# A change to a kernel

A Trainium2 kernel in raw Bass. Each change is traced through the code before it is run; then its result is given, and at the end why.

## The inputs

The reference program's inputs, by name, type and shape:

~~~text
x: float32 [4, 256, 256]
ctx_1024: float32 [4, 256, 128]
g_xattn: float32 [1]
g_ffn: float32 [1]
L0_xattn_in_proj_w: float32 [256, 128]
L0_xattn_conv_w: float32 [256, 4]
L0_xattn_conv_b: float32 [256]
L0_xattn_x_proj_w: float32 [40, 256]
L0_xattn_dt_proj_w: float32 [256, 8]
L0_xattn_dt_proj_b: float32 [256]
L0_xattn_A_log: float32 [256, 16]
L0_xattn_D: float32 [256]
L0_ffn_gate_w: float32 [256, 8]
L0_ffn_gate_b: float32 [8]
L0_ffn_expert_w: float32 [8, 256, 256]
L0_ffn_expert_b: float32 [8, 256]
~~~

## The kernel

This version passes the check below. Parts that the changes do not touch are left out, as marked.

~~~python
from contextlib import ExitStack
import concourse.bass as bass
from concourse import mybir
F32 = mybir.dt.float32
BF16 = mybir.dt.bfloat16
U32 = mybir.dt.uint32
ALU = mybir.AluOpType
ACT = mybir.ActivationFunctionType
P = 128
NB = 4
L = 256
DC = 4
DI = 256
DM = 128
NS = 16
DR = 8
NE = 8
H = DI // P
STRIP = 32
NJ = P // STRIP
GC = P // NS
NK = STRIP // GC
SB = H * NK
STEPS = NB * SB
NT = L // P
XD = DR + 2 * P
BANK = 512
JB = BANK // L
NU = NJ // JB
PARTS = 3
EPS = 1e-5
RESET = 1.0e30
A_LEAST = 1e-27
PAIR = 2
UNITS = NT * NE
WORK = 2
PE_AHEAD = 2
ACT_AHEAD = 2
DA_RING = 4
DU_RING = 3
RING = 7
DIRECT = 2
SUM_LAG = 2
COLS = {}
_at = 0
for _name, _n in (("conv_w", H * DC), ("conv_b", H), ("dt_b", H), ("a_log", H * NK * NJ), ("d", H), ("g", 2),
                  ("gate_b", NE), ("gate_w", 2 * NE), ("iota", NE), ("power", NB * H)):
    COLS[_name] = slice(_at, _at + _n)
    _at += _n
NCOLS = _at
FIRST = (("dt_lo", 0), ("b_rep", 0), ("dt0", 0), ("dt1", 0), ("c_rep", 0), ("dt_lo", 1), ("b_rep", 1))
PREPARE = (("dt_lo", -26), ("b_rep", -25), ("c_rep", -24), ("dt0", -22), ("dt1", -22), ("soft", -20), ("delta", -19),
           ("high", -18), ("rest", -17), ("mid", -12), ("low", -9))
PREPARE_1 = (("c_rep", 0), ("dt0", 0), ("dt1", 0), ("soft", 0), ("delta", 3), ("high", 4), ("rest", 5), ("mid", 7),
             ("low", 8))
Z_AT = (("z_exp", 6), ("z", 13))
FINISH = (("gate", 3), ("yt", 4), ("residual", 4), ("normalize", 6), ("xt", 7), ("logits", 9), ("choose", 9))
UNITS_FROM = 10
UNITS_IN = 13
FINISH_LAG = 4
AHEAD = (("yt", 3), ("residual", 1), ("normalize", 2), ("xt", 0), ("logits", 1), ("choose", 1))
def bank_of(b, unit):
    return NU * SB * (b + 1) + UNITS_FROM + unit * UNITS_IN // UNITS
def summed_late(b, tile):
    return bank_of(b, tile * NE + NE - 1) + FINISH_LAG >= NU * STEPS
def extra(b, unit):
    tile, e = divmod(unit, NE)
    late = summed_late(b, tile)
    return {NE // 2 - 1: [("fold_late" if late else "fold", b, tile)],
            NE - 1: [("combine" if late else "sum", b, tile)]}.get(e, [])
def schedule():
    banks = NU * SB
    last = NB * banks
    at = [[] for _ in range(last + 1)]
    for b in range(NB):
        for name, bank in Z_AT:
            at[banks * b + bank].append((name, b))
    for b in range(1, NB):
        for name, bank in PREPARE_1 if b == 1 else PREPARE:
            at[(0 if b == 1 else banks * b) + bank].append((name, b))
    left = []
    for b in range(NB - 1):
        for name, bank in FINISH:
            at[banks * (b + 1) + bank].append((name, b))
        for unit in range(UNITS):
            here = [("expert", b, unit)] + extra(b, unit)
            bank = bank_of(b, unit)
            if bank < last:
                at[bank] += here
            else:
                left += here
        for tile in range(NT):
            if not summed_late(b, tile):
                at[bank_of(b, tile * NE + NE - 1) + FINISH_LAG].append(("finish", b, tile))
    b = NB - 1
    tail = at[last]
    tail.append(("gate", b))
    for name, ahead in AHEAD:
        tail += left[:ahead] + [(name, b)]
        left = left[ahead:]
    tail += left
    for unit in range(UNITS):
        tail += [("expert", b, unit)] + extra(b, unit)
    return at
SCHEDULE = schedule()
def flamingo_block(nc, ctxt, inpt, xpt, dtwt, vecs, ident_in, pick_in, gather_in, direct_in, x_in, ew_in, eb_in, out):
    es = ExitStack()
    with es:
        def sb(name, shape, dt=F32):
            return es.enter_context(nc.sbuf_tensor(name, shape, dt))
        def pb(name, shape):
            return es.enter_context(nc.psum_tensor(name, shape, F32))
        def sem(name):
            return es.enter_context(nc.semaphore(name))
        turn = nc.dram_tensor("turn", (NB, PARTS, 2, H, P, L), BF16).ap()
        ctx = sb("ctx", [P, NB * L])
        w_in = sb("w_in", [P, DI])
        w_xp = sb("w_xp", [P, H, XD])
        w_dt = sb("w_dt", [DR, DI])
        vec = sb("vec", [P, NCOLS])
        ident = sb("ident", [P, P])
        spread = sb("spread", [PARTS * STRIP, NK, P], BF16)
        gather = sb("gather", [P, NK, STRIP])
        direct = sb("direct", [P, DIRECT, NJ, P])
        xs = sb("xs", [P, NB, H, L])
# ... lines 126 to 133 left out
        stats = sb("stats", [P, NB * H, 6])
# ... lines 135 to 140 left out
        eb_rest = sb("eb_rest", [P, NE * DI // P])
        eb_rows = sb("eb_rows", [P, NE * DI], BF16)
        ones = sb("ones", [P, P], BF16)
        conv = sb("conv", [P, H, NB * L])
        u = sb("u", [P, NB, H, L])
        dt_lo = sb("dt_lo", [DR, 2, L])
        b_rep = sb("b_rep", [P, 3, L])
        c_rep = sb("c_rep", [P, 3, L])
# ... lines 149 to 157 left out
        stack = sb("stack", [PARTS * STRIP, 2, 2, H * NJ, L], BF16)
        da = sb("da", [P, DA_RING, BANK])
        state = sb("state", [P, RING, NJ * L])
        yz = ctx[:, 0:H * L].rearrange("p (h l) -> p h l", h=H)
        skip = sb("skip", [P, H, P])
        x1 = sb("x1", [P, NB, NT, DI])
        stats2 = sb("stats2", [P, NB, NT, 6])
# ... lines 165 to 171 left out
        logits = sb("logits", [P, NT, NE])
# ... lines 173 to 179 left out
        delta_ps = pb("delta_ps", [P, 2, BANK])
        du_ps = pb("du_ps", [P, DU_RING, BANK])
        y_ps = pb("y_ps", [P, H, L])
        work = pb("work", [P, WORK, BANK])
        ld_ctx = [sem(f"ld_ctx{q}") for q in range(NB // PAIR)]
        ld_w, ld_xp, ld_vec, ld_sel, ld_x = sem("ld_w"), sem("ld_xp"), sem("ld_vec"), sem("ld_sel"), sem("ld_x")
        ld_direct = sem("ld_direct")
        ld_eb, ld_ew, eb_moved = sem("ld_eb"), sem("ld_ew"), sem("eb_moved")
        turned_out = [sem(f"turned_out{part}") for part in range(PARTS)]
        turned_in = [sem(f"turned_in{n}") for n in range(H + NB - 1)]
        stored = sem("stored")
        ones_made, eb_split, eb_cleared = sem("ones_made"), sem("eb_split"), sem("eb_cleared")
        z_vars, z_rstd, z_bias = sem("z_vars"), sem("z_rstd"), sem("z_bias")
        z_normed, z_exped, z_lned = sem("z_normed"), sem("z_exped"), sem("z_lned")
        z_sigmoid, z_gated = sem("z_sigmoid"), sem("z_gated")
        tanh_done, a_exped, a_made = sem("tanh_done"), sem("a_exped"), sem("a_made")
        in_ready, tap_done, conv_done = sem("in_ready"), sem("tap_done"), sem("conv_done")
        u_done = sem("u_done")
        sp_abs_done, sp_exped, sp_lned = sem("sp_abs_done"), sem("sp_exped"), sem("sp_lned")
        vals_done, high_done, rest_done, mid_done, low_done = (
            sem("vals_done"), sem("high_done"), sem("rest_done"), sem("mid_done"), sem("low_done"))
        work_ready = sem("work_ready")
# ... lines 202 to 208 left out
        masks_done, res_done = sem("masks_done"), sem("res_done")
        sum_step, experts_summed = sem("sum_step"), sem("experts_summed")
        dve_step, skip_made = sem("dve_step"), sem("skip_made")
        def in_bank(q, h):
            return (delta_ps[:, 0, :], delta_ps[:, 1, :], du_ps[:, 0, :], du_ps[:, 1, :])[q * H + h]
        def v(name, i=None):
            s = vec[:, COLS[name]]
            return s if i is None else s[:, i:i + 1]
# ... lines 217 to 219 left out
        def enlist(*item):
            order[item] = len(order)
        for task in all_tasks:
            kind, b = task[0], task[1]
            if kind in ("dt_lo", "b_rep", "c_rep", "dt0", "dt1"):
                enlist(kind, b)
            elif kind == "yt":
                for t in range(NT):
                    enlist("yt", b, t)
            elif kind == "xt":
# ... lines 230 to 235 left out
        def open_slot(pe, *item):
            k = order[item]
            if k >= WORK:
                pe.wait_ge(work_free[k % WORK], k // WORK)
            return work[:, k % WORK, 0:L]
        def await_slot(eng, *item):
            eng.wait_ge(work_ready, order[item] + 1)
            return work[:, order[item] % WORK, 0:L]
        def await_read(eng, *item):
            k = order[item]
            eng.wait_ge(work_free[k % WORK], k // WORK + 1)
        def free_of(*item):
            return work_free[order[item] % WORK]
        def halves_of(b):
            return [slice(h, h + 1) for h in range(H)] if b == 0 else [slice(0, H)]
        def parcels(b, n=None):
            return (0 if b == 0 else H + b - 1) + (len(halves_of(b)) if n is None else n + 1)
        def relu_of(b, t, first, end):
            return relus[:, (b * NT + t) % 2, first * DI:end * DI]
        block = es.enter_context(nc.Block())
        @block.sync
        def _(sp):
            sp.dma_start(w_in[:], inpt).then_inc(ld_w, 16)
            for q in range(NB // PAIR):
                cols = slice(q * PAIR * L, (q + 1) * PAIR * L)
                sp.dma_start(ctx[:, cols], ctxt[:, cols]).then_inc(ld_ctx[q], 16)
            sp.dma_start(w_xp[:], xpt).then_inc(ld_xp, 16)
            sp.dma_start(w_dt[:], dtwt).then_inc(ld_xp, 16)
            sp.dma_start(spread[:], pick_in).then_inc(ld_sel, 16)
            sp.dma_start(gather[:], gather_in).then_inc(ld_sel, 16)
            sp.dma_start(direct[:], direct_in).then_inc(ld_direct, 16)
            sp.dma_start(ident[:], ident_in).then_inc(ld_sel, 16)
            def turn_parts(b):
                if b >= 2:
                    sp.wait_ge(delta_ready, NU * SB * (b - 1))
                    sp.wait_ge(du_ready, NU * SB * (b - 1))
                for n, hs in enumerate(halves_of(b)):
                    for part, done in enumerate((high_done, mid_done, low_done)):
                        sp.wait_ge(done, parcels(b, n))
                        sp.dma_start(turn[b, part, :, hs].rearrange("v h p l -> p v h l"),
                                     parts[:, b % 2, part, :, hs]).then_inc(turned_out[part], 16)
                        if part:
                            gather_part(b, n, hs, part - 1)
                    gather_part(b, n, hs, PARTS - 1)
            def gather_part(b, n, hs, part):
                sp.wait_ge(turned_out[part], 16 * parcels(b, n))
                for which in range(2):
                    source = turn[b, part, which, hs].rearrange("h (j c) l -> c (h j) l", c=STRIP)
                    groups = slice(hs.start * NJ, hs.stop * NJ)
                    sp.dma_start(stack[part * STRIP:(part + 1) * STRIP, b % 2, which, groups],
                                 source).then_inc(turned_in[parcels(b, n) - 1], 16)
            def store(b, t):
                sp.wait_ge(res_done, b * NT + t + 1)
                sp.dma_start(out[b, t * P:(t + 1) * P, :], x1[:, b, t, :]).then_inc(stored, 16)
            turn_parts(0)
            sp.dma_start(ew[:], ew_in).then_inc(ld_ew, 16)
            sp.wait_ge(eb_split, 5)
            sp.wait_ge(eb_cleared, 1)
            for part in range(PARTS):
                sp.dma_start(eb_rows[part:part + 1, :], ebp[:, part, :]).then_inc(eb_moved, 16)
            for tasks in SCHEDULE:
                for task in tasks:
                    if task[0] == "low":
                        turn_parts(task[1])
                    if task[0] in ("combine", "finish"):
                        store(task[1], task[2])
            for arrived in turned_in:
                sp.wait_ge(arrived, 16 * PARTS * 2)
            sp.wait_ge(stored, 16 * NB * NT)
        @block.gpsimd
        def _(pool):
# ... lines 307 to 331 left out
            def low(b, n=0):
                hs = halves_of(b)[n]
                pool.wait_ge(mid_done, parcels(b, n))
                if b >= 2:
                    pool.wait_ge(turned_out[2], 16 * parcels(b - 2))
                nc.gpsimd.tensor_tensor(parts[:, b % 2, 2, :, hs], vals_rest[:, :, hs], parts[:, b % 2, 1, :, hs],
                                        ALU.subtract).then_inc(low_done, 1)
# ... lines 339 to 361 left out
            def fold(b, t):
                for e in (NE // 2 - 2, NE // 2 - 1):
                    await_read(pool, "expert", b, t * NE + e)
                nc.gpsimd.tensor_tensor(relu_of(b, t, 0, 2), relu_of(b, t, 0, 2), relu_of(b, t, 2, 4),
                                        ALU.add).then_inc(sum_step, 1)
# ... lines 367 to 383 left out
            def scale_states(i):
                b = i // SB
                pool.wait_ge(scanned, NU * (i + 1))
                c_wide = c_rep[:, b % 3, :].rearrange("p (a l) -> p a l", a=1).broadcast_to([P, NJ, L])
                strips = state[:, i % RING, :].rearrange("p (j l) -> p j l", j=NJ)
                nc.gpsimd.tensor_tensor(strips, strips, c_wide,
                                        ALU.mult).then_inc(scaled, 1)
# ... lines 391 to 402 left out
        @block.scalar
        def _(act):
            act.dma_start(vec[:], vecs).then_inc(ld_vec, 16)
            act.dma_start(xs[:], x_in.rearrange("b (h p) l -> p (b h) l", p=P)).then_inc(ld_x, 16)
            act.dma_start(eb[:], eb_in).then_inc(ld_eb, 16)
            nc.scalar.preload_act_table_set("silu_and_others")
            act.wait_ge(ld_vec, 16)
            nc.scalar.activation(tanh_g[:], v("g"), ACT.Tanh).then_inc(tanh_done, 1)
            for q in range(NB // PAIR):
                for h in range(H):
                    act.wait_ge(in_ready, H * q + h + 1)
                    nc.scalar.activation(conv[:, h, q * PAIR * L:(q + 1) * PAIR * L], in_bank(q, h), ACT.Identity,
                                         bias=v("conv_b", h), scale=v("conv_w", h * DC + DC - 1)).then_inc(tap_done, 1)
            def exp_delta(m):
                act.wait_ge(delta_ready, m + 1)
                if m >= DA_RING:
                    act.wait_ge(scanned, m - DA_RING + 1)
                for j in range(JB):
                    at = m % (NU * SB) * JB + j
                    cols = slice(j * L, (j + 1) * L)
                    ins = nc.scalar.activation(da[:, m % DA_RING, cols], delta_ps[:, m % 2, cols], ACT.Exp,
                                               scale=a_neg[:, at:at + 1])
                ins.then_inc(da_ready, 1)
            def activate_u(b):
                act.wait_ge(conv_done, H * (b // PAIR + 1))
                nc.scalar.activation(u[:, b], conv[:, :, b * L:(b + 1) * L], ACT.Silu).then_inc(u_done, 1)
            def exp_z(b):
                act.wait_ge(z_bias, 1)
                if b:
                    act.wait_ge(z_gated, b)
                if b >= 2:
                    act.wait_ge(yz_done, b - 1)
                for h in range(H):
                    t = b * H + h
                    ins = nc.scalar.activation(z_norm[:, h, :], xs[:, b, h, :], ACT.Identity, scale=rstd[:, t:t + 1],
                                               bias=neg_mean_rstd[:, t:t + 1])
                ins.then_inc(z_normed, 1)
                act.wait_ge(z_normed, b + 1)
                nc.scalar.activation(gate_z[:, b % 2], z_norm[:], ACT.Exp, scale=-1.0).then_inc(z_exped, 1)
                act.wait_ge(z_exped, b + 1)
                nc.scalar.activation(gate_z[:, b % 2], gate_z[:, b % 2], ACT.Ln, bias=1.0).then_inc(z_lned, 1)
                act.wait_ge(z_lned, b + 1)
                nc.scalar.activation(gate_z[:, b % 2], gate_z[:, b % 2], ACT.Exp, scale=-1.0).then_inc(z_sigmoid, 1)
            def copy_dt_lo(b):
                ps = await_slot(act, "dt_lo", b)
                nc.scalar.activation(dt_lo[:, b % 2, :], ps[0:DR, :], ACT.Copy).then_inc(free_of("dt_lo", b), 1)
            def copy_rep(name, rep, b):
                if b >= 3:
                    act.wait_ge(dbu_done, NU * SB * (b - 2))
                    act.wait_ge(scaled, SB * (b - 2))
                ps = await_slot(act, name, b)
                nc.scalar.activation(rep[:, b % 3, :], ps, ACT.Copy).then_inc(free_of(name, b), 1)
            def soften(h, b):
                ps = await_slot(act, f"dt{h}", b)
                if b:
                    act.wait_ge(vals_done, parcels(b - 1))
                nc.scalar.activation(sp_abs[:, h, :], ps, ACT.Abs, bias=v("dt_b", h)).then_inc(sp_abs_done, 1)
                nc.scalar.activation(sp_relu[:, h, :], ps, ACT.Relu, bias=v("dt_b", h)).then_inc(
                    free_of(f"dt{h}", b), 1)
            def soft(b):
                for n, hs in enumerate(halves_of(b)):
                    soften_exp(b, n, hs)
            def soften_exp(b, n, hs):
                act.wait_ge(sp_abs_done, H * b + hs.stop)
                nc.scalar.activation(sp_exp[:, hs], sp_abs[:, hs], ACT.Exp, scale=-1.0).then_inc(sp_exped, 1)
                act.wait_ge(sp_exped, parcels(b, n))
                nc.scalar.activation(sp_ln[:, hs], sp_exp[:, hs], ACT.Ln, bias=1.0).then_inc(sp_lned, 1)
            def high(b, n=0):
                hs = halves_of(b)[n]
                act.wait_ge(vals_done, parcels(b, n))
                if b >= 2:
                    act.wait_ge(turned_out[0], 16 * parcels(b - 2))
                nc.scalar.activation(parts[:, b % 2, 0, :, hs], vals[:, :, hs], ACT.Copy).then_inc(high_done, 1)
            def mid(b, n=0):
                hs = halves_of(b)[n]
                act.wait_ge(rest_done, parcels(b, n))
                if b >= 2:
                    act.wait_ge(turned_out[1], 16 * parcels(b - 2))
                nc.scalar.activation(parts[:, b % 2, 1, :, hs], vals_rest[:, :, hs], ACT.Copy).then_inc(mid_done, 1)
            def normalize(b):
                act.wait_ge(x1_bias, b + 1)
                for t in range(NT):
                    if b:
                        await_read(act, "xt", b - 1, t)
                    nc.scalar.activation(xn[:, t, :], x1[:, b, t, :], ACT.Identity, scale=rstd2[:, b, t:t + 1],
                                         bias=bias2[:, b, t:t + 1]).then_inc(xn_done, 1)
            def copy_xnt(b):
                for t in range(NT):
                    ps = await_slot(act, "xt", b, t)
                    nc.scalar.activation(xnt[:, b, t], ps.rearrange("p (k c) -> p k c", k=2), ACT.Copy).then_inc(
                        free_of("xt", b, t), 1)
# ... lines 494 to 499 left out
                ps = await_slot(act, "expert", b, unit)
                nc.scalar.activation(relus[:, tile % 2, e * DI:(e + 1) * DI], ps, ACT.Relu,
                                     scale=mask[:, b, unit // NE, e:e + 1]).then_inc(free_of("expert", b, unit), 1)
            run = {"z_exp": exp_z, "dt_lo": copy_dt_lo,
                   "b_rep": lambda b: copy_rep("b_rep", b_rep, b), "c_rep": lambda b: copy_rep("c_rep", c_rep, b),
                   "dt0": lambda b: soften(0, b), "dt1": lambda b: soften(1, b), "soft": soft, "high": high,
                   "mid": mid, "normalize": normalize, "xt": copy_xnt, "expert": expert}
            activate_u(0)
            activate_u(1)
            run["dt_lo"](0)
            run["b_rep"](0)
            act.wait_ge(ld_sel, 48)
            for h in range(H):
                nc.scalar.activation(skip[:, h, :], ident[:], ACT.Copy, scale=v("d", h)).then_inc(skip_made, 1)
            activate_u(2)
            activate_u(3)
            nc.scalar.preload_act_table_set("natural_log_exp_and_others")
            nc.scalar.activation(a_exp[:], v("a_log"), ACT.Exp).then_inc(a_exped, 1)
            for n, hs in enumerate(halves_of(0)):
                run[f"dt{n}"](0)
                soften_exp(0, n, hs)
            for name in ("c_rep",):
                run[name](0)
            act.wait_ge(a_made, 1)
            high(0, 0)
            run["dt_lo"](1)
            mid(0, 0)
            high(0, 1)
            exp_delta(0)
            run["b_rep"](1)
            mid(0, 1)
            for m in range(1, ACT_AHEAD):
                exp_delta(m)
            for i in range(STEPS):
                for n in range(NU):
                    if NU * i + n + ACT_AHEAD < NU * STEPS:
# ... lines 536 to 543 left out
        def _(dve):
            steps = [0]
            def link(ins):
                steps[0] += 1
                ins.then_inc(dve_step, 1)
                dve.wait_ge(dve_step, steps[0])
            def convolve(q):
                cols = slice(q * PAIR * L, (q + 1) * PAIR * L)
                step_of = [0] * H
                for lag in range(1, DC):
                    for h in range(H):
                        ps = in_bank(q, h).rearrange("p (b l) -> p b l", b=PAIR)
                        acc = conv[:, h, cols].rearrange("p (b l) -> p b l", b=PAIR)
                        if lag == 1:
                            dve.wait_ge(tap_done, H * q + h + 1)
                        else:
                            dve.wait_ge(dve_step, step_of[h])
                        ins = nc.vector.scalar_tensor_tensor(
                            out=acc[:, :, lag:], in0=ps[:, :, :L - lag], scalar=v("conv_w", h * DC + DC - 1 - lag),
                            in1=acc[:, :, lag:], op0=ALU.mult, op1=ALU.add)
                        if lag < DC - 1:
                            steps[0] += 1
                            step_of[h] = steps[0]
                            ins.then_inc(dve_step, 1)
                        else:
                            ins.then_inc(conv_done, 1)
            def gate_of_z(b):
                dve.wait_ge(z_sigmoid, b + 1)
                nc.vector.tensor_tensor(gate_z[:, b % 2], z_norm[:], gate_z[:, b % 2], ALU.mult).then_inc(z_gated, 1)
            def delta(b):
                for n, hs in enumerate(halves_of(b)):
                    dve.wait_ge(sp_exped, parcels(b, n))
                    link(nc.vector.tensor_scalar(sp_rest[:, hs], sp_exp[:, hs], 1.0, -1.0, ALU.add, ALU.add))
                    link(nc.vector.tensor_tensor(sp_fix[:, hs], sp_exp[:, hs], sp_rest[:, hs], ALU.subtract))
                    dve.wait_ge(sp_lned, parcels(b, n))
                    link(nc.vector.tensor_tensor(sp_rest[:, hs], sp_ln[:, hs], sp_fix[:, hs], ALU.add))
                    if b:
                        dve.wait_ge(rest_done, parcels(b - 1))
                    if b == 1:
                        dve.wait_ge(delta_ready, NU * DIRECT)
                    link(nc.vector.tensor_tensor(vals[:, 0, hs], sp_relu[:, hs], sp_rest[:, hs], ALU.add))
                    dve.wait_ge(u_done, b + 1)
                    link(nc.vector.tensor_tensor(vals[:, 1, hs], vals[:, 0, hs], u[:, b, hs], ALU.mult))
                    nc.vector.memset(vals[:, 0, hs, 0:1], RESET).then_inc(vals_done, 1)
            def make_dbu(m):
                b = m // (NU * SB)
                dve.wait_ge(du_ready, m + 1)
                if m % (NU * SB) == 0:
                    await_read(dve, "b_rep", b)
                b_wide = b_rep[:, b % 3, :].rearrange("p (a l) -> p a l", a=1).broadcast_to([P, JB, L])
                bank = du_ps[:, m % DU_RING, :].rearrange("p (j l) -> p j l", j=JB)
                nc.vector.tensor_tensor(bank, bank, b_wide, ALU.mult).then_inc(dbu_done, 1)
# ... lines 596 to 604 left out
            def gate(b):
                dve.wait_ge(summed, (b + 1) * SB)
                dve.wait_ge(z_gated, b + 1)
                nc.vector.tensor_tensor(yz[:], y_ps[:], gate_z[:, b % 2], ALU.mult).then_inc(yz_done, 1)
# ... lines 609 to 633 left out
            def fold_late(b, t):
                for e in (NE // 2 - 2, NE // 2 - 1):
                    await_read(dve, "expert", b, t * NE + e)
                link(nc.vector.tensor_tensor(relu_of(b, t, 0, 2), relu_of(b, t, 0, 2), relu_of(b, t, 2, 4), ALU.add))
            def finish(b, t):
                dve.wait_ge(experts_summed, b * NT + t + 1)
                nc.vector.scalar_tensor_tensor(out=x1[:, b, t, :], in0=relu_of(b, t, 0, 1),
                                               scalar=half_tanh[:, 0:1], in1=x1[:, b, t, :], op0=ALU.mult,
                                               op1=ALU.add).then_inc(res_done, 1)
            def combine(b, t):
                def relu(first, end):
                    return relu_of(b, t, first, end)
                def onto_x1(e):
                    return nc.vector.scalar_tensor_tensor(out=x1[:, b, t, :], in0=relu(e, e + 1),
                                                          scalar=half_tanh[:, 0:1], in1=x1[:, b, t, :],
                                                          op0=ALU.mult, op1=ALU.add)
# ... lines 650 to 655 left out
                link(onto_x1(0))
                await_read(dve, "expert", b, t * NE + NE - 1)
                onto_x1(NE - 1).then_inc(res_done, 1)
            run = {"z": gate_of_z, "delta": delta, "gate": gate, "residual": residual,
                   "choose": choose, "fold_late": fold_late, "finish": finish, "combine": combine}
            convolve(0)
            convolve(1)
            dve.wait_ge(ld_x, 16)
            for t in range(NB * H):
                last = nc.vector.bn_stats(stats[:, t, :], xs[:, t // H, t % H, :])
            link(last)
            for t in range(NB * H):
                last = nc.vector.bn_aggr(moments[:, t, :], stats[:, t, :])
            link(last)
# ... lines 670 to 672 left out
            nc.vector.tensor_scalar(a_neg[:], a_exp[:], A_LEAST, -1.0, ALU.max, ALU.mult).then_inc(a_made, 1)
            dve.wait_ge(tanh_done, 1)
            link(nc.vector.tensor_scalar(half_tanh[:], tanh_g[:, 1:2], 0.5, None, ALU.mult))
            delta(0)
            make_dbu(0)
            for i in range(STEPS):
                for n in range(NU):
                    if NU * i + n + 1 < NU * STEPS:
                        make_dbu(NU * i + n + 1)
# ... lines 682 to 694 left out
                    run[task[0]](*task[1:])
        @block.tensor
        def _(pe):
            pe.wait_ge(ld_w, 16)
            for q in range(NB // PAIR):
                pe.wait_ge(ld_ctx[q], 16)
                for h in range(H):
                    nc.tensor.matmul(in_bank(q, h), w_in[:, h * P:(h + 1) * P],
                                     ctx[:, q * PAIR * L:(q + 1) * PAIR * L], start=True,
                                     stop=True).then_inc(in_ready, 1)
            def project_u(name, cols, b):
                pe.wait_ge(u_done, b + 1)
                ps = open_slot(pe, name, b)
                for h in range(H):
                    ins = nc.tensor.matmul(ps[0:cols.stop - cols.start, :], w_xp[:, h, cols], u[:, b, h, :],
                                           start=(h == 0), stop=(h == H - 1))
                ins.then_inc(work_ready, 1)
            def project_dt(h, b):
                await_read(pe, "dt_lo", b)
                ps = open_slot(pe, f"dt{h}", b)
                nc.tensor.matmul(ps, w_dt[:, h * P:(h + 1) * P], dt_lo[:, b % 2, :], start=True,
                                 stop=True).then_inc(work_ready, 1)
# ... lines 717 to 728 left out
            def spread_unit(m):
                b = m // (NU * SB)
                if m == 0:
                    pe.wait_ge(ld_direct, 16)
                    pe.wait_ge(conv_done, H * NB // PAIR)
                    pe.wait_ge(vals_done, 1)
                if m == NU * DIRECT:
                    pe.wait_ge(ld_sel, 48)
# ... lines 737 to 796 left out
            run = {"dt_lo": lambda b: project_u("dt_lo", slice(0, DR), b),
                   "b_rep": lambda b: project_u("b_rep", slice(DR, DR + P), b),
                   "c_rep": lambda b: project_u("c_rep", slice(DR + P, DR + 2 * P), b),
                   "dt0": lambda b: project_dt(0, b), "dt1": lambda b: project_dt(1, b),
                   "yt": turn_y, "xt": turn_xn, "logits": choose, "expert": expert}
            pe.wait_ge(ld_xp, 32)
            for name, b in FIRST:
                run[name](b)
# ... lines 805 to 820 left out
def kernel(x, ctx_1024, g_xattn, g_ffn, L0_xattn_in_proj_w, L0_xattn_conv_w, L0_xattn_conv_b, L0_xattn_x_proj_w,
# ... lines 822 to 827 left out
    def halves(a):
        a = np.asarray(a).reshape(H, P, -1)
        return a.transpose(1, 0, 2).reshape(P, -1)
    def rows(a):
        return np.broadcast_to(np.asarray(a).reshape(1, -1), (P, np.asarray(a).size))
    a_log = np.asarray(L0_xattn_A_log).reshape(H, NJ, NK, GC, NS).transpose(3, 4, 0, 2, 1).reshape(P, H * NK * NJ)
    vecs = np.concatenate([
        halves(L0_xattn_conv_w), halves(L0_xattn_conv_b), halves(L0_xattn_dt_proj_b), a_log, halves(L0_xattn_D),
        rows(g_xattn), rows(g_ffn), rows(L0_ffn_gate_b), halves(L0_ffn_gate_w),
        rows(np.arange(NE, dtype=np.float32)), rows(np.full(NB * H, -0.5, np.float32))], axis=1)
    choice = np.zeros((STRIP, NK, GC, NS), np.float32)
# ... lines 839 to 843 left out
    xp = np.concatenate([xp[:DR], np.tile(xp[DR:DR + NS], (GC, 1)), np.tile(xp[DR + NS:], (GC, 1))], axis=0)
    arrays = {
        "ctxt": np.asarray(ctx_1024).transpose(2, 0, 1).reshape(DM, NB * L),
        "inpt": np.asarray(L0_xattn_in_proj_w).T,
        "xpt": xp.T.reshape(H, P, XD).transpose(1, 0, 2),
        "dtwt": np.asarray(L0_xattn_dt_proj_w).T,
        "vecs": vecs,
        "ident_in": np.eye(P, dtype=np.float32),
        "pick_in": np.tile(choice, (PARTS, 1, 1)).astype(ml_dtypes.bfloat16),
# ... lines 853 to 861 left out
    aps = {k: nc.dram_tensor(k, a.shape, mybir.dt.from_np(a.dtype), kind="ExternalInput").ap()
           for k, a in arrays.items()}
    out = nc.dram_tensor("out", (NB, L, DI), F32, kind="ExternalOutput").ap()
# ... lines 865 to 867 left out
~~~

## The check

Each version is built for the chip and then run in the instruction-level simulator with its race detector on. The run must end, and the outputs must be finite and agree with the reference within bounds. A version can fail by a data race, a semaphore race, a deadlock, NaN or inf, wrong values, a read of memory that it has not written, or a refusal by the build. The simulator fills memory that was never written with NaN and refuses most reads of bytes that still belong to an earlier tile.

## Change 1, to the kernel above

~~~diff
--- before.py
+++ after.py
@@ -39,20 +39,22 @@
 DA_RING = 4
 DU_RING = 3
 RING = 7
-DIRECT = 2
+DIRECT = 3
 SUM_LAG = 2
+WARM = 34
 COLS = {}
 _at = 0
-for _name, _n in (("conv_w", H * DC), ("conv_b", H), ("dt_b", H), ("a_log", H * NK * NJ), ("d", H), ("g", 2),
+for _name, _n in (("conv_b", H), ("dt_b", H), ("a_log", H * NK * NJ), ("d", H), ("g", 2),
                   ("gate_b", NE), ("gate_w", 2 * NE), ("iota", NE), ("power", NB * H)):
     COLS[_name] = slice(_at, _at + _n)
     _at += _n
 NCOLS = _at
-FIRST = (("dt_lo", 0), ("b_rep", 0), ("dt0", 0), ("dt1", 0), ("c_rep", 0), ("dt_lo", 1), ("b_rep", 1))
-PREPARE = (("dt_lo", -26), ("b_rep", -25), ("c_rep", -24), ("dt0", -22), ("dt1", -22), ("soft", -20), ("delta", -19),
-           ("high", -18), ("rest", -17), ("mid", -12), ("low", -9))
-PREPARE_1 = (("c_rep", 0), ("dt0", 0), ("dt1", 0), ("soft", 0), ("delta", 3), ("high", 4), ("rest", 5), ("mid", 7),
-             ("low", 8))
+FIRST = (("dt_lo", 0), ("dt0", 0), ("dt1", 0), ("b_rep", 0))
+PREPARE = (("dt_lo", -20), ("b_rep", -19), ("c_rep", -18), ("dt0", -18), ("dt1", -18), ("soft", -16), ("delta", -15),
+           ("high", -14), ("rest", -13), ("mid", -10), ("low", -8))
+PREPARE_1 = (("dt_lo", 3), ("b_rep", 3), ("c_rep", 4), ("dt0", 4), ("dt1", 4), ("soft", 5), ("delta", 6), ("high", 7),
+             ("rest", 7), ("mid", 9), ("low", 9))
+INPUT = {1: ((0, 0), 1, 2), 2: ((6, 7), 8, 9), 3: ((10, 11), 12, 13)}
 Z_AT = (("z_exp", 6), ("z", 13))
 FINISH = (("gate", 3), ("yt", 4), ("residual", 4), ("normalize", 6), ("xt", 7), ("logits", 9), ("choose", 9))
 UNITS_FROM = 10
@@ -75,6 +77,12 @@
     for b in range(NB):
         for name, bank in Z_AT:
             at[banks * b + bank].append((name, b))
+    at[0].append(("c_rep", 0))
+    for b, (halves, sigmoid, activate) in INPUT.items():
+        for h, bank in enumerate(halves):
+            at[bank].append(("in", b, h))
+        at[sigmoid].append(("sigmoid", b))
+        at[activate].append(("u", b))
     for b in range(1, NB):
         for name, bank in PREPARE_1 if b == 1 else PREPARE:
             at[(0 if b == 1 else banks * b) + bank].append((name, b))
@@ -103,7 +111,7 @@
         tail += [("expert", b, unit)] + extra(b, unit)
     return at
 SCHEDULE = schedule()
-def flamingo_block(nc, ctxt, inpt, xpt, dtwt, vecs, ident_in, pick_in, gather_in, direct_in, x_in, ew_in, eb_in, out):
+def flamingo_block(nc, ctxt, inpt, xpt, dtwt, vecs, ident_in, pick_in, gather_in, direct_in, x_in, ew_in, eb_in, taps_in, out):
     es = ExitStack()
     with es:
         def sb(name, shape, dt=F32):
@@ -115,6 +123,8 @@
         turn = nc.dram_tensor("turn", (NB, PARTS, 2, H, P, L), BF16).ap()
         ctx = sb("ctx", [P, NB * L])
         w_in = sb("w_in", [P, DI])
+        taps = sb("taps", [P, DC, DI])
+        w_tap = sb("w_tap", [P, DC, DI])
         w_xp = sb("w_xp", [P, H, XD])
         w_dt = sb("w_dt", [DR, DI])
         vec = sb("vec", [P, NCOLS])
@@ -141,7 +151,8 @@
         eb_rest = sb("eb_rest", [P, NE * DI // P])
         eb_rows = sb("eb_rows", [P, NE * DI], BF16)
         ones = sb("ones", [P, P], BF16)
-        conv = sb("conv", [P, H, NB * L])
+        minus_cb = sb("minus_cb", [P, H])
+        sig = sb("sig", [P, H, L])
         u = sb("u", [P, NB, H, L])
         dt_lo = sb("dt_lo", [DR, 2, L])
         b_rep = sb("b_rep", [P, 3, L])
@@ -158,7 +169,7 @@
         stack = sb("stack", [PARTS * STRIP, 2, 2, H * NJ, L], BF16)
         da = sb("da", [P, DA_RING, BANK])
         state = sb("state", [P, RING, NJ * L])
-        yz = ctx[:, 0:H * L].rearrange("p (h l) -> p h l", h=H)
+        yz = sb("yz", [P, H, L])
         skip = sb("skip", [P, H, P])
         x1 = sb("x1", [P, NB, NT, DI])
         stats2 = sb("stats2", [P, NB, NT, 6])
@@ -181,8 +192,9 @@
         du_ps = pb("du_ps", [P, DU_RING, BANK])
         y_ps = pb("y_ps", [P, H, L])
         work = pb("work", [P, WORK, BANK])
-        ld_ctx = [sem(f"ld_ctx{q}") for q in range(NB // PAIR)]
-        ld_w, ld_xp, ld_vec, ld_sel, ld_x = sem("ld_w"), sem("ld_xp"), sem("ld_vec"), sem("ld_sel"), sem("ld_x")
+        ld_ctx = [sem(f"ld_ctx{q}") for q in range(2)]
+        ld_taps = [sem(f"ld_taps{tap}") for tap in range(DC)]
+        ld_w, ld_xp, ld_vec, ld_sel, ld_x = sem("ld_w"), sem("ld_xp"), sem("ld_vec"), sem("ld_sel"), [sem(f"ld_x{q}") for q in range(2)]
         ld_direct = sem("ld_direct")
         ld_eb, ld_ew, eb_moved = sem("ld_eb"), sem("ld_ew"), sem("eb_moved")
         turned_out = [sem(f"turned_out{part}") for part in range(PARTS)]
@@ -193,8 +205,8 @@
         z_normed, z_exped, z_lned = sem("z_normed"), sem("z_exped"), sem("z_lned")
         z_sigmoid, z_gated = sem("z_sigmoid"), sem("z_gated")
         tanh_done, a_exped, a_made = sem("tanh_done"), sem("a_exped"), sem("a_made")
-        in_ready, tap_done, conv_done = sem("in_ready"), sem("tap_done"), sem("conv_done")
-        u_done = sem("u_done")
+        tap_scaled, in_ready, u_first, u_done = sem("tap_scaled"), sem("in_ready"), sem("u_first"), sem("u_done")
+        cb_made, sig_exped, sig_lned, sig_done = sem("cb_made"), sem("sig_exped"), sem("sig_lned"), sem("sig_done")
         sp_abs_done, sp_exped, sp_lned = sem("sp_abs_done"), sem("sp_exped"), sem("sp_lned")
         vals_done, high_done, rest_done, mid_done, low_done = (
             sem("vals_done"), sem("high_done"), sem("rest_done"), sem("mid_done"), sem("low_done"))
@@ -209,8 +221,11 @@
         masks_done, res_done = sem("masks_done"), sem("res_done")
         sum_step, experts_summed = sem("sum_step"), sem("experts_summed")
         dve_step, skip_made = sem("dve_step"), sem("skip_made")
-        def in_bank(q, h):
-            return (delta_ps[:, 0, :], delta_ps[:, 1, :], du_ps[:, 0, :], du_ps[:, 1, :])[q * H + h]
+        def await_u(eng, b):
+            if b:
+                eng.wait_ge(u_done, H * b)
+            else:
+                eng.wait_ge(u_first, H)
         def v(name, i=None):
             s = vec[:, COLS[name]]
             return s if i is None else s[:, i:i + 1]
@@ -223,6 +238,8 @@
             kind, b = task[0], task[1]
             if kind in ("dt_lo", "b_rep", "c_rep", "dt0", "dt1"):
                 enlist(kind, b)
+            elif kind == "in":
+                enlist(*task)
             elif kind == "yt":
                 for t in range(NT):
                     enlist("yt", b, t)
@@ -256,14 +273,16 @@
         @block.sync
         def _(sp):
             sp.dma_start(w_in[:], inpt).then_inc(ld_w, 16)
-            for q in range(NB // PAIR):
-                cols = slice(q * PAIR * L, (q + 1) * PAIR * L)
-                sp.dma_start(ctx[:, cols], ctxt[:, cols]).then_inc(ld_ctx[q], 16)
+            for tap in reversed(range(DC)):
+                sp.dma_start(taps[:, tap, :], taps_in[tap:tap + 1, :].broadcast_to([P, DI])).then_inc(ld_taps[tap], 16)
+                if tap == DC - 1:
+                    sp.dma_start(ctx[:, 0:L], ctxt[:, 0:L]).then_inc(ld_ctx[0], 16)
             sp.dma_start(w_xp[:], xpt).then_inc(ld_xp, 16)
             sp.dma_start(w_dt[:], dtwt).then_inc(ld_xp, 16)
+            sp.dma_start(direct[:], direct_in).then_inc(ld_direct, 16)
+            sp.dma_start(ctx[:, L:], ctxt[:, L:]).then_inc(ld_ctx[1], 16)
             sp.dma_start(spread[:], pick_in).then_inc(ld_sel, 16)
             sp.dma_start(gather[:], gather_in).then_inc(ld_sel, 16)
-            sp.dma_start(direct[:], direct_in).then_inc(ld_direct, 16)
             sp.dma_start(ident[:], ident_in).then_inc(ld_sel, 16)
             def turn_parts(b):
                 if b >= 2:
@@ -384,6 +403,8 @@
             def scale_states(i):
                 b = i // SB
                 pool.wait_ge(scanned, NU * (i + 1))
+                if i % SB == 0:
+                    await_read(pool, "c_rep", b)
                 c_wide = c_rep[:, b % 3, :].rearrange("p (a l) -> p a l", a=1).broadcast_to([P, NJ, L])
                 strips = state[:, i % RING, :].rearrange("p (j l) -> p j l", j=NJ)
                 nc.gpsimd.tensor_tensor(strips, strips, c_wide,
@@ -403,16 +424,13 @@
         @block.scalar
         def _(act):
             act.dma_start(vec[:], vecs).then_inc(ld_vec, 16)
-            act.dma_start(xs[:], x_in.rearrange("b (h p) l -> p (b h) l", p=P)).then_inc(ld_x, 16)
+            for q in range(2):
+                pair = slice(q * PAIR, (q + 1) * PAIR)
+                act.dma_start(xs[:, pair], x_in[pair].rearrange("b (h p) l -> p (b h) l", p=P)).then_inc(ld_x[q], 16)
             act.dma_start(eb[:], eb_in).then_inc(ld_eb, 16)
             nc.scalar.preload_act_table_set("silu_and_others")
             act.wait_ge(ld_vec, 16)
             nc.scalar.activation(tanh_g[:], v("g"), ACT.Tanh).then_inc(tanh_done, 1)
-            for q in range(NB // PAIR):
-                for h in range(H):
-                    act.wait_ge(in_ready, H * q + h + 1)
-                    nc.scalar.activation(conv[:, h, q * PAIR * L:(q + 1) * PAIR * L], in_bank(q, h), ACT.Identity,
-                                         bias=v("conv_b", h), scale=v("conv_w", h * DC + DC - 1)).then_inc(tap_done, 1)
             def exp_delta(m):
                 act.wait_ge(delta_ready, m + 1)
                 if m >= DA_RING:
@@ -423,9 +441,24 @@
                     ins = nc.scalar.activation(da[:, m % DA_RING, cols], delta_ps[:, m % 2, cols], ACT.Exp,
                                                scale=a_neg[:, at:at + 1])
                 ins.then_inc(da_ready, 1)
-            def activate_u(b):
-                act.wait_ge(conv_done, H * (b // PAIR + 1))
-                nc.scalar.activation(u[:, b], conv[:, :, b * L:(b + 1) * L], ACT.Silu).then_inc(u_done, 1)
+            def first_u():
+                for h in range(H):
+                    act.wait_ge(in_ready, h + 1)
+                    nc.scalar.activation(u[:, 0, h, :], du_ps[:, h, 0:L], ACT.Silu, bias=v("conv_b", h)).then_inc(
+                        u_first, 1)
+            def exp_in(b, h):
+                ps = await_slot(act, "in", b, h)
+                if h == 0 and b == 1:
+                    act.wait_ge(cb_made, 1)
+                if h == 0 and b > 1:
+                    act.wait_ge(u_done, H * (b - 1))
+                nc.scalar.activation(sig[:, h, :], ps, ACT.Exp, bias=minus_cb[:, h:h + 1], scale=-1.0).then_inc(
+                    sig_exped, 1)
+            def sigmoid(b):
+                act.wait_ge(sig_exped, H * b)
+                nc.scalar.activation(sig[:], sig[:], ACT.Ln, bias=1.0).then_inc(sig_lned, 1)
+                act.wait_ge(sig_lned, b)
+                nc.scalar.activation(sig[:], sig[:], ACT.Exp, scale=-1.0).then_inc(sig_done, 1)
             def exp_z(b):
                 act.wait_ge(z_bias, 1)
                 if b:
@@ -500,36 +533,27 @@
                 ps = await_slot(act, "expert", b, unit)
                 nc.scalar.activation(relus[:, tile % 2, e * DI:(e + 1) * DI], ps, ACT.Relu,
                                      scale=mask[:, b, unit // NE, e:e + 1]).then_inc(free_of("expert", b, unit), 1)
-            run = {"z_exp": exp_z, "dt_lo": copy_dt_lo,
+            run = {"z_exp": exp_z, "in": exp_in, "sigmoid": sigmoid, "dt_lo": copy_dt_lo,
                    "b_rep": lambda b: copy_rep("b_rep", b_rep, b), "c_rep": lambda b: copy_rep("c_rep", c_rep, b),
                    "dt0": lambda b: soften(0, b), "dt1": lambda b: soften(1, b), "soft": soft, "high": high,
                    "mid": mid, "normalize": normalize, "xt": copy_xnt, "expert": expert}
-            activate_u(0)
-            activate_u(1)
-            run["dt_lo"](0)
-            run["b_rep"](0)
-            act.wait_ge(ld_sel, 48)
-            for h in range(H):
-                nc.scalar.activation(skip[:, h, :], ident[:], ACT.Copy, scale=v("d", h)).then_inc(skip_made, 1)
-            activate_u(2)
-            activate_u(3)
+            first_u()
             nc.scalar.preload_act_table_set("natural_log_exp_and_others")
             nc.scalar.activation(a_exp[:], v("a_log"), ACT.Exp).then_inc(a_exped, 1)
             for n, hs in enumerate(halves_of(0)):
                 run[f"dt{n}"](0)
                 soften_exp(0, n, hs)
-            for name in ("c_rep",):
-                run[name](0)
+            run["b_rep"](0)
             act.wait_ge(a_made, 1)
+            exp_delta(0)
             high(0, 0)
-            run["dt_lo"](1)
+            exp_delta(1)
             mid(0, 0)
             high(0, 1)
-            exp_delta(0)
-            run["b_rep"](1)
             mid(0, 1)
-            for m in range(1, ACT_AHEAD):
-                exp_delta(m)
+            act.wait_ge(ld_sel, 48)
+            for h in range(H):
+                nc.scalar.activation(skip[:, h, :], ident[:], ACT.Copy, scale=v("d", h)).then_inc(skip_made, 1)
             for i in range(STEPS):
                 for n in range(NU):
                     if NU * i + n + ACT_AHEAD < NU * STEPS:
@@ -547,31 +571,17 @@
                 steps[0] += 1
                 ins.then_inc(dve_step, 1)
                 dve.wait_ge(dve_step, steps[0])
-            def convolve(q):
-                cols = slice(q * PAIR * L, (q + 1) * PAIR * L)
-                step_of = [0] * H
-                for lag in range(1, DC):
-                    for h in range(H):
-                        ps = in_bank(q, h).rearrange("p (b l) -> p b l", b=PAIR)
-                        acc = conv[:, h, cols].rearrange("p (b l) -> p b l", b=PAIR)
-                        if lag == 1:
-                            dve.wait_ge(tap_done, H * q + h + 1)
-                        else:
-                            dve.wait_ge(dve_step, step_of[h])
-                        ins = nc.vector.scalar_tensor_tensor(
-                            out=acc[:, :, lag:], in0=ps[:, :, :L - lag], scalar=v("conv_w", h * DC + DC - 1 - lag),
-                            in1=acc[:, :, lag:], op0=ALU.mult, op1=ALU.add)
-                        if lag < DC - 1:
-                            steps[0] += 1
-                            step_of[h] = steps[0]
-                            ins.then_inc(dve_step, 1)
-                        else:
-                            ins.then_inc(conv_done, 1)
+            def activate_u(b):
+                dve.wait_ge(sig_done, b)
+                for h in range(H):
+                    ps = await_slot(dve, "in", b, h)
+                    nc.vector.scalar_tensor_tensor(out=u[:, b, h, :], in0=ps, scalar=v("conv_b", h), in1=sig[:, h, :],
+                                                   op0=ALU.add, op1=ALU.mult).then_inc(u_done, 1)
             def gate_of_z(b):
                 dve.wait_ge(z_sigmoid, b + 1)
                 nc.vector.tensor_tensor(gate_z[:, b % 2], z_norm[:], gate_z[:, b % 2], ALU.mult).then_inc(z_gated, 1)
-            def delta(b):
-                for n, hs in enumerate(halves_of(b)):
+            def delta(b, parts_of_b=None):
+                for n, hs in enumerate(halves_of(b)) if parts_of_b is None else parts_of_b:
                     dve.wait_ge(sp_exped, parcels(b, n))
                     link(nc.vector.tensor_scalar(sp_rest[:, hs], sp_exp[:, hs], 1.0, -1.0, ALU.add, ALU.add))
                     link(nc.vector.tensor_tensor(sp_fix[:, hs], sp_exp[:, hs], sp_rest[:, hs], ALU.subtract))
@@ -582,7 +592,7 @@
                     if b == 1:
                         dve.wait_ge(delta_ready, NU * DIRECT)
                     link(nc.vector.tensor_tensor(vals[:, 0, hs], sp_relu[:, hs], sp_rest[:, hs], ALU.add))
-                    dve.wait_ge(u_done, b + 1)
+                    await_u(dve, b)
                     link(nc.vector.tensor_tensor(vals[:, 1, hs], vals[:, 0, hs], u[:, b, hs], ALU.mult))
                     nc.vector.memset(vals[:, 0, hs, 0:1], RESET).then_inc(vals_done, 1)
             def make_dbu(m):
@@ -656,14 +666,23 @@
                 link(onto_x1(0))
                 await_read(dve, "expert", b, t * NE + NE - 1)
                 onto_x1(NE - 1).then_inc(res_done, 1)
-            run = {"z": gate_of_z, "delta": delta, "gate": gate, "residual": residual,
+            run = {"z": gate_of_z, "u": activate_u, "delta": delta, "gate": gate, "residual": residual,
                    "choose": choose, "fold_late": fold_late, "finish": finish, "combine": combine}
-            convolve(0)
-            convolve(1)
-            dve.wait_ge(ld_x, 16)
-            for t in range(NB * H):
-                last = nc.vector.bn_stats(stats[:, t, :], xs[:, t // H, t % H, :])
-            link(last)
+            dve.wait_ge(ld_w, 16)
+            for tap in reversed(range(DC)):
+                dve.wait_ge(ld_taps[tap], 16)
+                nc.vector.tensor_tensor(w_tap[:, tap, :], w_in[:], taps[:, tap, :], ALU.mult).then_inc(tap_scaled, 1)
+            dve.wait_ge(ld_vec, 16)
+            nc.vector.tensor_scalar(minus_cb[:], v("conv_b"), -1.0, None, ALU.mult).then_inc(cb_made, 1)
+            def stats_of_x(q):
+                dve.wait_ge(ld_x[q], 16)
+                for t in range(q * PAIR * H, (q + 1) * PAIR * H):
+                    ins = nc.vector.bn_stats(stats[:, t, :], xs[:, t // H, t % H, :])
+                return ins
+            stats_of_x(0)
+            ps = await_slot(dve, "dt_lo", 0)
+            nc.vector.tensor_copy(dt_lo[:, 0, :], ps[0:DR, :]).then_inc(free_of("dt_lo", 0), 1)
+            link(stats_of_x(1))
             for t in range(NB * H):
                 last = nc.vector.bn_aggr(moments[:, t, :], stats[:, t, :])
             link(last)
@@ -673,8 +692,10 @@
             nc.vector.tensor_scalar(a_neg[:], a_exp[:], A_LEAST, -1.0, ALU.max, ALU.mult).then_inc(a_made, 1)
             dve.wait_ge(tanh_done, 1)
             link(nc.vector.tensor_scalar(half_tanh[:], tanh_g[:, 1:2], 0.5, None, ALU.mult))
-            delta(0)
+            first = list(enumerate(halves_of(0)))
+            delta(0, first[:1])
             make_dbu(0)
+            delta(0, first[1:])
             for i in range(STEPS):
                 for n in range(NU):
                     if NU * i + n + 1 < NU * STEPS:
@@ -695,15 +716,26 @@
                     run[task[0]](*task[1:])
         @block.tensor
         def _(pe):
-            pe.wait_ge(ld_w, 16)
-            for q in range(NB // PAIR):
-                pe.wait_ge(ld_ctx[q], 16)
-                for h in range(H):
-                    nc.tensor.matmul(in_bank(q, h), w_in[:, h * P:(h + 1) * P],
-                                     ctx[:, q * PAIR * L:(q + 1) * PAIR * L], start=True,
-                                     stop=True).then_inc(in_ready, 1)
+            pe.wait_ge(ones_made, 1)
+            for n in range(WARM):
+                nc.tensor.matmul(delta_ps[:, 0, 0:P], ones[:], ones[:], start=True, stop=True)
+            def convolve(ps, b, h):
+                for lag in range(DC):
+                    if b == 0 and h == 0:
+                        pe.wait_ge(tap_scaled, lag + 1)
+                    ins = nc.tensor.matmul(ps[:, lag:L], w_tap[:, DC - 1 - lag, h * P:(h + 1) * P],
+                                           ctx[:, b * L:(b + 1) * L - lag], start=(lag == 0), stop=(lag == DC - 1))
+                return ins
+            pe.wait_ge(ld_ctx[0], 16)
+            for h in range(H):
+                convolve(du_ps[:, h, 0:L], 0, h).then_inc(in_ready, 1)
+            def project_in(b, h):
+                if b == 1 and h == 0:
+                    pe.wait_ge(ld_ctx[1], 16)
+                ps = open_slot(pe, "in", b, h)
+                convolve(ps, b, h).then_inc(work_ready, 1)
             def project_u(name, cols, b):
-                pe.wait_ge(u_done, b + 1)
+                await_u(pe, b)
                 ps = open_slot(pe, name, b)
                 for h in range(H):
                     ins = nc.tensor.matmul(ps[0:cols.stop - cols.start, :], w_xp[:, h, cols], u[:, b, h, :],
@@ -730,7 +762,7 @@
                 b = m // (NU * SB)
                 if m == 0:
                     pe.wait_ge(ld_direct, 16)
-                    pe.wait_ge(conv_done, H * NB // PAIR)
+                    pe.wait_ge(u_first, H)
                     pe.wait_ge(vals_done, 1)
                 if m == NU * DIRECT:
                     pe.wait_ge(ld_sel, 48)
@@ -798,7 +830,7 @@
                    "b_rep": lambda b: project_u("b_rep", slice(DR, DR + P), b),
                    "c_rep": lambda b: project_u("c_rep", slice(DR + P, DR + 2 * P), b),
                    "dt0": lambda b: project_dt(0, b), "dt1": lambda b: project_dt(1, b),
-                   "yt": turn_y, "xt": turn_xn, "logits": choose, "expert": expert}
+                   "in": project_in, "yt": turn_y, "xt": turn_xn, "logits": choose, "expert": expert}
             pe.wait_ge(ld_xp, 32)
             for name, b in FIRST:
                 run[name](b)
@@ -832,7 +864,7 @@
         return np.broadcast_to(np.asarray(a).reshape(1, -1), (P, np.asarray(a).size))
     a_log = np.asarray(L0_xattn_A_log).reshape(H, NJ, NK, GC, NS).transpose(3, 4, 0, 2, 1).reshape(P, H * NK * NJ)
     vecs = np.concatenate([
-        halves(L0_xattn_conv_w), halves(L0_xattn_conv_b), halves(L0_xattn_dt_proj_b), a_log, halves(L0_xattn_D),
+        halves(L0_xattn_conv_b), halves(L0_xattn_dt_proj_b), a_log, halves(L0_xattn_D),
         rows(g_xattn), rows(g_ffn), rows(L0_ffn_gate_b), halves(L0_ffn_gate_w),
         rows(np.arange(NE, dtype=np.float32)), rows(np.full(NB * H, -0.5, np.float32))], axis=1)
     choice = np.zeros((STRIP, NK, GC, NS), np.float32)
@@ -845,6 +877,7 @@
     arrays = {
         "ctxt": np.asarray(ctx_1024).transpose(2, 0, 1).reshape(DM, NB * L),
         "inpt": np.asarray(L0_xattn_in_proj_w).T,
+        "taps_in": np.asarray(L0_xattn_conv_w).reshape(DI, DC).T,
         "xpt": xp.T.reshape(H, P, XD).transpose(1, 0, 2),
         "dtwt": np.asarray(L0_xattn_dt_proj_w).T,
         "vecs": vecs,
~~~

### Trace

**Step 1. The diff, hunk by hunk.**
- Constants: `DIRECT` 2→3, `WARM`, `conv_w` leaves `COLS`, new `FIRST`, `PREPARE`, `PREPARE_1`, `INPUT`.
- `schedule()`: adds `("c_rep", 0)`, `("in", b, h)`, `("sigmoid", b)`, `("u", b)`.
- Buffers: adds `taps`, `w_tap`, `minus_cb`, `sig` and a separate `yz`; drops `conv`; `direct` grows.
- Semaphores: `ld_ctx` by 2, `ld_taps`, `ld_x` by 2, `tap_scaled`, `u_first`, `u_done`, `cb_made`, `sig_*`; `tap_done` and `conv_done` go.
- `await_u` replaces `in_bank`; `"in"` items are enlisted in the `work` ring.
- SP: tap loads, split `ctx` load, earlier `direct`.
- Pool: `scale_states` awaits the `c_rep` copy.
- ACT: split `xs` load, `first_u`, `exp_in`, `sigmoid`, new prologue.
- DVE: tap scaling, `minus_cb`, split statistics, the `dt_lo` 0 copy, `activate_u`, split `delta(0)`.
- PE: warm matmuls into `delta_ps` bank 0, `convolve`, `project_in`, new waits.
- Host: `taps_in`, and `vecs` without `conv_w`.

**Step 2. Convolution values.** `w_tap[:, tap]` is `w_in * taps[:, tap]`, with `taps_in` of shape [4, 256] broadcast to 128 partitions. Lag 0 uses tap 3 over all 256 columns with start. Lag 3 uses tap 0 on `ps[:, 3:256]`, reading `ctx[:, b*256 : (b+1)*256-3]`. The starting matmul covers every column, so the later ones accumulate on set bits. DVE scales taps 3, 2, 1, 0, and PE waits for `tap_scaled` 1, 2, 3, 4. Each load has its own semaphore (`ld_taps[tap]`, `ld_w`). For b=1, columns 256 to 511 lie in the second load, closed by `pe.wait_ge(ld_ctx[1], 16)`.

**Step 3. Warm matmuls.** Is `ones` written first? `pe.wait_ge(ones_made, 1)` precedes them; the memset itself is left out. The bf16 operands are legal, and the output is 128 fp32 columns in one bank. `spread_unit(0)` later writes that bank on PE, and the Trainium skill's PSUM page says matmul writes land in issue order.

**Step 4. First input in `du_ps` banks 0 and 1.** Could unit 0 overwrite them before ACT reads? `first_u` increments `u_first` after each of two reads, and `spread_unit(0)` has `pe.wait_ge(u_first, H)`, H=2. Closed.

**Step 5. Counts of `u`.** `activate_u(1)` brings `u_done` to 2, b=2 to 4, b=3 to 6. `await_u` asks for `H * b`: 2, 4, 6. These agree. Block 0 uses `u_first` ≥ 2.

**Step 6. `sig`.** `exp_in(1, 0)` waits for `cb_made`. `sigmoid(1)` waits for `sig_exped` ≥ 2, then `sig_lned` ≥ 1. DVE waits for `sig_done` ≥ 1. `exp_in(2, 0)` waits for `u_done` ≥ 2 before overwriting. Both the write after read and the read after write are closed.

**Step 7. Prologue progress.** DVE copies `dt_lo` 0 after `await_slot(dve, "dt_lo", 0)`, needing PE's projection, which needs `u_first` from ACT, which needs `in_ready` and so the four tap products DVE has already issued. No cycle. ACT's `a_exp` precedes `soften`; DVE's `a_made` follows `tanh_done`'s producer in ACT order. `delta(0, first[:1])` gives `vals_done` 1, which releases `spread_unit(0)`. `make_dbu(0)` needs the `b_rep` 0 copy, placed on ACT before `act.wait_ge(a_made, 1)`. ACT can then run `exp_delta(0)` and `high(0, 0)`. The body of `spread_unit` is partly left out; `DIRECT`=3 spans steps 0 to 2, fewer than NK=4.

**Step 8. The `work` ring, numbered.** `FIRST` gives `dt_lo` 0 k=0, `dt0` k=1, `dt1` k=2, `b_rep` 0 k=3. The line building `all_tasks` is left out, but the PE runs `FIRST` and then the schedule. Bank 0 adds `c_rep` 0 k=4, `in(1,0)` k=5, `in(1,1)` k=6. Bank 3 adds `dt_lo` 1, k=7. Slot 0 holds k=0, 2, 4, 6; slot 1 holds k=1, 3, 5, 7.

`open_slot` waits for `work_free[k % WORK]` ≥ `k // WORK`, so every item must increment its slot's semaphore exactly once:
- k=0: DVE copy, `free_of("dt_lo", 0)`.
- k=1, k=2: the Relu of `soften`.
- k=3, k=4: `copy_rep`.
- k=5, k=6: which instruction increments `free_of("in", ...)`?

**Step 9. Readers of an `"in"` slot.** There are two. `exp_in` ends in `.then_inc(sig_exped, 1)`. `activate_u` ends with `op0=ALU.add, op1=ALU.mult).then_inc(u_done, 1)`. Neither touches `work_free`. `sigmoid` increments only `sig_lned` and `sig_done`, and `project_in` increments `work_ready`. Could a left-out line supply it? The diff shows every altered line and adds none with `free_of("in", ...)`, and the earlier kernel had no such item. `open_slot` is unchanged and does not excuse these items.

**Step 10. Values at the stop.**
- k=5 needs `work_free[1]` ≥ 2: k=1 and k=3 give 2. It opens.
- k=6 needs `work_free[0]` ≥ 3: k=0, 2, 4 give 3. It opens.
- k=7 needs `work_free[1]` ≥ 3: only 2 arrive, since k=5 adds none.

All later increments of slot 1 belong to items that PE opens after k=7, so PE stays at `open_slot(pe, "dt_lo", 1)`. `u_done` does reach 2, so `await_u(pe, 1)` passes first. With PE stopped, `delta_ready` and `du_ready` cease; ACT stops in `exp_delta` or `await_slot("dt_lo", 1)`, DVE in `make_dbu`, Pool on `scanned`, and SP in `turn_parts(1)`. The relative lead of PE does not matter, because no engine adds the missing increment. A different numbering in the unseen list would keep the deficit, since six `"in"` items release nothing.

**Step 11. Remaining places.** `scale_states(0)` awaits `c_rep` 0 through `await_read`: k=4, `work_free[0]` ≥ 3. ACT supplies it, closed. `yz` no longer overlays `ctx`, which block 3 still reads in banks 10 and 11. SBUF growth is about 6 KiB; the total cannot be formed, as declarations are left out. `conv_w` is removed from both `COLS` and `vecs`, so offsets stay aligned. The STT in `activate_u` has one PSUM input and one SBUF input, both legal on VectorE.

**Step 12. Weighing.** No race, unwritten read or illegal operand is found ahead of bank 3. The one fault is certain on every schedule: `"in"` slots are never returned, and PE waits for a third increment that no instruction makes. The forecast is a hang in the first block, with a small remainder for an unseen build refusal.

Verdict before the run: it deadlocks (chance of passing: 3 in 100).

### Result

The version deadlocked.

~~~text
DeadlockException: Deadlock detected!
simulate(): machine quiescent with 18 timeline(s) still parked — deadlock:
  Core 0: ACT waits for PE, PE waits for ACT.
  Core 0: ACT is stuck at I-480 (Activation, kernel.py:481): work_ready (Sem155) is 7 and must be >= 8. PE I-1791 (Matmult, kernel.py:741) would add 1, but comes 1 instruction after I-1790, where PE is stuck; 102 more instructions would add to it.
  Core 0: PE is stuck at I-1790 (Matmult, kernel.py:741): work_free1 (Sem157) is 2 and must be >= 3. ACT I-480 (Activation, kernel.py:481) would add 1, but ACT is stuck at it; 49 more instructions would add to it.
  Core 0: SP is stuck at I-102 (DMACopy, kernel.py:294): high_done (Sem151) is 2 and must be >= 3. ACT I-528 (A
~~~

## Trying a fix

Steps 8 to 10 found this fault. PE is stuck at I-1790 because `work_free1` is 2 and must be >= 3, and ACT waits at I-480 for `work_ready` 8: item k=7 behind the unreturned k=5. The last slot reader, `activate_u`, must return it; `await_u` can count those returns.

~~~diff
--- before.py
+++ after.py
@@ -224,5 +224,6 @@
         def await_u(eng, b):
             if b:
-                eng.wait_ge(u_done, H * b)
+                for h in range(H):
+                    await_read(eng, "in", b, h)
             else:
                 eng.wait_ge(u_first, H)
@@ -452,5 +453,5 @@
                     act.wait_ge(cb_made, 1)
                 if h == 0 and b > 1:
-                    act.wait_ge(u_done, H * (b - 1))
+                    await_u(act, b - 1)
                 nc.scalar.activation(sig[:, h, :], ps, ACT.Exp, bias=minus_cb[:, h:h + 1], scale=-1.0).then_inc(
                     sig_exped, 1)
@@ -577,5 +578,5 @@
                     ps = await_slot(dve, "in", b, h)
                     nc.vector.scalar_tensor_tensor(out=u[:, b, h, :], in0=ps, scalar=v("conv_b", h), in1=sig[:, h, :],
-                                                   op0=ALU.add, op1=ALU.mult).then_inc(u_done, 1)
+                                                   op0=ALU.add, op1=ALU.mult).then_inc(free_of("in", b, h), 1)
             def gate_of_z(b):
                 dve.wait_ge(z_sigmoid, b + 1)
~~~

k=5 now brings `work_free1` to 3, so k=7 opens. ACT's read is ordered before the release through `sig_done`, and each slot's later increments follow `open_slot`. Left-out lines could still wait on `u_done`. The tightest point is bank 12: `dt_lo` 2 needs `u` 3 from DVE's bank 13, which needs `make_dbu(14)`; this holds if PE likely spreads unit 14 before bank 12's tasks. Success is favoured. Chance of passing: 77 in 100.

The patched version passed the check.

The pass confirms that the missing returns were the fault and that no further fault stops the check; the patched version was not run on a chip. The patch cures it: each `"in"` slot is returned after its last read, and `await_u` still waits for both halves. The forecast guessed at left-out lines on `u_done` and on when PE spreads unit 14. The declaration of `u_done` now stands without an increment and could go.

## Why change 1 failed

The deciding rule is the code's own: `open_slot` counts on one return per item of the `work` ring, made after the item's last read. A signal that the result is ready does not count.

Before the change no such item existed. The input products lay in the banks named by `in_bank`, outside the ring, and `conv_done` held `spread_unit(0)` back from them.

A chip would hang too, since every instruction that could make the third increment waits behind the stop itself; the Trainium skill's page on debugging hangs names unsatisfiable semaphore waits as a cause (not run).

The trace in hindsight. The forecast of a hang was right, and Steps 8 to 10 decided it.

One detail of Step 10 is false: it says that all later increments of slot 1 belong to items that PE opens after k=7. The message shows that ACT I-480, the copy of k=7 itself, would make the next one. It cannot run until k=7 is filled, so the forecast stands.

Step 8's numbering rested on the left-out line that builds `all_tasks`, and the message's counts agree with it. Step 10 left ACT's place open between `exp_delta` and `await_slot`; the message shows the `work_ready` wait. Step 3's memset of `ones` and Step 7's `spread_unit` body are also left out, and the pass brought no fault there to light.

To carry over. When a change puts a new kind of item into a ring of slots guarded by counted waits, find for each such item the one increment of its slot's release semaphore, and see that it is made only after the item's last read, on the last reader or on an instruction ordered after it. A semaphore that only tells consumers the result is ready does not return the slot.
